# A change to a kernel

A Trainium2 kernel in Tile. Each change is traced through the code before it is run; then its result is given, and at the end why.

## The inputs

From the reference program:

~~~python
kernel_name = 'mk_prb_d2_jaxref_r4_18b752'
~~~

The reference program's inputs, by name, type and shape:

~~~text
L0_attn_x: float32 [8, 512, 256]
L0_attn_W_DKV: float32 [256, 64]
L0_attn_W_UK: float32 [64, 256]
L0_attn_W_UV: float32 [64, 256]
L0_attn_W_UQ: float32 [256, 256]
L0_attn_W_O: float32 [256, 256]
L0_ffn_w1_w: float32 [1024, 256]
L0_ffn_w1_s: float32 [1024]
L0_ffn_w2_w: float32 [1024, 256]
L0_ffn_w2_s: float32 [1024]
L0_ffn_h1_w: float32 [1024, 1024]
L0_ffn_h1_s: float32 [1024]
L0_ffn_h2_w: float32 [1024, 1024]
L0_ffn_h2_s: float32 [1024]
L0_ffn_w3_w: float32 [256, 1024]
L0_ffn_w3_s: float32 [256]
L1_attn_Wqkv: float32 [768, 256]
L1_attn_Wout: float32 [256, 256]
L1_attn_Wpos: float32 [16, 4]
L1_attn_coeffs: float32 [4, 101]
L1_ffn_controller: float32 [256, 16, 4]
L1_ffn_f1: float32 [256, 16, 4, 64]
L1_ffn_f2: float32 [16, 4, 64, 256]
L1_ffn_bias: float32 [16, 4, 64]
~~~

## The kernel

This version passes the check below. Parts that the changes do not touch are left out, as marked.

~~~python
from collections import deque
from contextlib import ExitStack
import numpy as np
import concourse.bass as bass
import concourse.tile as tile
from concourse import mybir
from concourse._compat import with_exitstack
from concourse.masks import make_identity
F32 = mybir.dt.float32
F32R = mybir.dt.float32r
I32 = mybir.dt.int32
BF16 = mybir.dt.bfloat16
AF = mybir.ActivationFunctionType
ALU = mybir.AluOpType
AX = mybir.AxisListType
PSUM = bass.MemoryType.PSUM
DRAM = bass.MemoryType.DRAM
P = 128
B, S, D = 8, 512, 256
NT = B * S // P
TPB = S // P
H, HD = 16, 16
LAT = 64
HID = 1024
NO = HID // P
NTAP, NFILT, RES = 101, 4, 128
ES, ESZ, NE = 64, 64, 16
SKEW = 896
BIG = 1e30
EPS = 1e-5
# ... lines 31 to 33 left out
C_CAUSAL = 26
C_ALL = 538
def shape_constants():
# ... lines 37 to 45 left out
    at = idx[None, :] - np.arange(NTAP)[:, None]
    ramp = np.zeros((NTAP, 2 * S), np.float32)
# ... lines 48 to 50 left out
def block_kernel(ctx: ExitStack, tc: tile.TileContext, a: dict, out: bass.AP):
    nc = tc.nc
    cpool = ctx.enter_context(tc.tile_pool(name="const", bufs=1))
    dram = ctx.enter_context(tc.tile_pool(name="dram", bufs=1, space=DRAM))
    turn = [0]
    def evacuate(dst, src):
        turn[0] ^= 1
        if turn[0]:
# ... lines 59 to 64 stand in the diff
        nc.sync.dma_start(to[b], tokens(src, b))
    def leave_x(b, dst):
        nc.sync.dma_start(tokens(dst, b), x[b])
    def tokens(src, b):
        if src.shape[1] == D:
            return src[b * S : (b + 1) * S, :].rearrange("(t p) d -> p t d", p=P)
        return src[b * P : (b + 1) * P, :].rearrange("p (t d) -> p t d", d=D)
    x1d = dram.tile([B * P, TPB * D], F32, name="x1d")
    x2d = dram.tile([B * P, TPB * D], F32, name="x2d")
# ... lines 74 to 76 left out
    xt1d = dram.tile([B * P, 2 * S], F32, name="xt1d")
    cst = cpool.tile([P, C_CAUSAL], F32, name="cst")
    nc.scalar.dma_start(cst, a["cst"][:, :C_CAUSAL])
    ident = cpool.tile([P, P], F32, name="ident")
    make_identity(nc, ident)
    def load_k(pool, name, width, eng, k=D):
        t = pool.tile([P, k // P, width], F32, name=name)
        eng.dma_start(t, a[name].rearrange("(k p) n -> p k n", p=P))
        return t
# ... lines 86 to 116 stand in the diff
        for _ in transpose_steps(srcs, dst, psum, tag, evacuate):
            pass
    def transpose_steps(srcs, dst, psum, tag, evacuate):
        for i in range(0, len(srcs), 2):
# ... lines 121 to 127 stand in the diff
                ps.rearrange("p d j q -> p d (j q)"),
            )
            yield
    ROW_M = 96
    def split(pool, ps, scale, dst, reverse, bufs):
# ... lines 133 to 143 stand in the diff
    qd1, kd1 = in_dram("qd1"), in_dram("kd1")
    ready1 = set()
    ORDERED = {
        mybir.EngineType.PE,
        mybir.EngineType.DVE,
        mybir.EngineType.Activation,
# ... lines 150 to 169 stand in the diff
            self.prp = pool("prep", 2)
            self.cnp = pool("cn", cn_bufs)
            self.stacks = []
            for i in range(stacks):
                qs = self.fixed.tile([P, 4, S], F32R, name=f"qs{i}")
                ks = self.fixed.tile([P, 4, S], F32R, name=f"ks{i}")
                self.stacks.append((qs, ks))
            self.vst = []
            for i in range(2):
                self.vst.append(self.fixed.tile([P, 4, TPB, 4, 2 * HD], F32, name=f"vst{i}"))
            self.qd, self.kd = qd, kd
# ... lines 181 to 187 stand in the diff
            self.prompt = deque()
            self.tasks = deque()
# ... lines 190 to 201 stand in the diff
                v_ps.rearrange("p j (g r e) -> p j g r e", g=4, e=HD),
            )
        def load(self, t):
            if t >= len(self.order):
                return
            b, g = self.order[t]
            assert (b, g // 2) in self.ready
            if 0 < t < len(self.stacks):
                self.clear(t)
            qs, ks = self.stacks[t % len(self.stacks)]
            rows = slice(g % 2 * 8 * HD, (g % 2 + 1) * 8 * HD)
            q = self.qd[b, g // 2][rows, :].rearrange("(r p) t -> p r t", p=2 * HD)
            k = self.kd[b, g // 2][rows, :].rearrange("(r p) t -> p r t", p=2 * HD)
            for i in range(2):
                nc.sync.dma_start(qs[32 * i : 32 * i + 32].bitcast(F32), q)
            nc.sync.dma_start(ks[0:32].bitcast(F32), k)
            nc.sync.dma_start(ks[32:48].bitcast(F32), k[16:32])
            nc.sync.dma_start(ks[48:64].bitcast(F32), k[0:16])
            least = self.work.tile([P, TPB, 4], F32, tag="least", name="least", bufs=3)
            self.jobs[t] = {"qs": qs, "ks": ks, "v": self.vst[b % len(self.vst)][:, g], "least": least, "p": {}}
        def first(self, s, r):
            t, c = divmod(s, 4)
            job = self.jobs[t]
# ... lines 225 to 231 stand in the diff
                start=True,
                stop=True,
            )
            if self.causal:
                add = self.mask[:, 384 - c * P :]
# ... lines 237 to 265 stand in the diff
            base = min(lo, 256)
            if r == 0:
                job["p"][j] = self.pts.tile([P, 4, S], F32, tag="pt", name="pt")
            pt = job["p"][j]
            pair = base == 256
# ... lines 271 to 302 stand in the diff
                    compare_op=ALU.is_ge,
                    fill=0.0,
# ... lines 305 to 313 stand in the diff
            lo = j * P if self.causal else 0
# ... lines 315 to 321 stand in the diff
                    start=(j == 0),
                    stop=(j == 3),
                )
# ... lines 325 to 348 stand in the diff
                ALU.mult,
            )
# ... lines 351 to 376 stand in the diff
                            start=(d == 0),
# ... lines 378 to 446 stand in the diff
            done()
        yield
    def prep1(b, xn, pools, psum, tag, wqkv, bufs, evacuate):
        for t in range(TPB):
            normalise(1, b, t, xn[:, t, :], xn)
            if t % 2:
# ... lines 453 to 466 stand in the diff
                yield from project(
                    pools[1],
                    psum,
                    tag,
                    [(wqkv[:, k, cols], xt[:, k, :]) for k in range(2)],
                    scale,
                    dst[b, m],
                    (lambda: ready1.add((b, m))) if kind else None,
                    not kind,
                    bufs,
                )
    vbias = dram.tile([H, 2 * S], F32, name="vbias")
    with ExitStack() as layer0:
        wpool = layer0.enter_context(tc.tile_pool(name="ffw", bufs=1))
# ... lines 481 to 496 stand in the diff
                for r in range(0, k // P, rows):
# ... lines 498 to 588 stand in the diff
                    att.keep_v(b, t, v_ps)
                    yield
            def looks_once():
                next(looks, None)
                yield
            def extra0(t):
                if t < 0:
                    fetch_x(xpool, 0, a["x"])
                    fetch_x(xpool, 1, a["x"])
                    att.tasks.append(prep0(0))
                    att.tasks.append(values0(0))
                    return
                if t % 4 == 0 and t // 4 + 1 < B:
                    att.tasks.append(prep0(t // 4 + 1))
                if t % 4 == 2 and t // 4 + 1 < B:
                    att.tasks.append(values0(t // 4 + 1))
                if t % 4 == 3 and t // 4 + 2 < B:
                    fetch_x(xpool, t // 4 + 2, a["x"])
                if t == 3:
                    att.spare.append(bias_by_distance())
                if t % 4:
                    att.prompt.append(looks_once())
            att = Attention(
# ... lines 612 to 618 stand in the diff
                None,
                wo,
# ... lines 621 to 624 left out
            with tc.manual_schedule(engines=ORDERED):
                att.run(extra0)
                assert next(looks, None) is None
        def feed_forward(fast):
            WT = F32R if fast else F32
            with ExitStack() as st:
# ... lines 631 to 634 left out
                ps_f = st.enter_context(tc.tile_pool(name="ps_f", bufs=6, space=PSUM))
                ps_o = st.enter_context(tc.tile_pool(name="ps_o", bufs=2, space=PSUM))
# ... lines 637 to 672 left out
                for b in range(B):
# ... lines 674 to 708 left out
                    for t in range(TPB):
                        rows = slice(t * P, (t + 1) * P)
                        ps = ps_o.tile([P, D], F32, tag="o", name="ffo")
# ... lines 712 to 717 left out
                assert next(ahead, None) is None
        differ = nc.values_load(flag[0:1, 0:1], min_val=0, max_val=4095)
# ... lines 720 to 723 left out
    with ExitStack() as st:
        att1 = Attention(
# ... lines 726 to 732 stand in the diff
            lambda g, r, c: bias[4 * g + r][:, c * P : c * P + S],
            None,
            lambda b: fetch_x(xpool, b, x2d),
# ... lines 736 to 738 left out
        lpool = st.enter_context(tc.tile_pool(name="l1", bufs=1))
        xpool = st.enter_context(tc.tile_pool(name="x1", bufs=1))
        bpool = st.enter_context(tc.tile_pool(name="bias", bufs=1))
        wqkv = load_k(lpool, "wqkvT", 3 * D, nc.scalar)
        wout = load_k(lpool, "woutT", D, nc.scalar)
        att1.w_out = wout
        bias = {}
        def load_bias(heads):
            for h in heads:
                bias[h] = bpool.tile([P, SKEW], F32, name=f"bias{h}")
                row = vbias[h : h + 1, 0:1]
                nc.sync.dma_start(bias[h], bass.AP(row.tensor, row.offset, [[1, P], [1, SKEW]]))
                yield
# ... lines 752 to 771 stand in the diff
                            start=(k == 0),
# ... lines 773 to 779 stand in the diff
            if t < 0:
                att1.ready = ready1
                return
            if t == 0:
                for _ in load_bias(range(4)):
                    pass
# ... lines 786 to 792 stand in the diff
            if t % 4 == 0 and t // 4 + 1 < B:
                att1.tasks.append(prep_here(t // 4 + 1))
            if t % 4 == 2 and t // 4 + 1 < B:
                att1.tasks.append(values1(t // 4 + 1))
        with tc.manual_schedule(engines=ORDERED):
            att1.run(extra1)
    NG = 64
    NP = ES // 2
    with ExitStack() as st:
        pool = lambda name, bufs, **k: st.enter_context(tc.tile_pool(name=name, bufs=bufs, **k))
# ... lines 803 to 805 left out
        ps_a = pool("ps_a", 3, space=PSUM)
        ps_b = pool("ps_b", 3, space=PSUM)
        ps_c = pool("ps_c", 2, space=PSUM)
        def fetch_xn(b):
            t = work.tile([P, TPB, D], F32, tag="xn", name="xn1")
# ... lines 811 to 813 left out
            t = work.tile([P, 2, S], F32, tag="xt", name="xt")
# ... lines 815 to 890 left out
                hi = work.tile([P, D], F32R, tag="hi", name="hi", bufs=2)
                nc.scalar.copy(hi, xn[:, t, :])
                lo = work.tile([P, D], F32R, tag="lo", name="lo", bufs=2)
# ... lines 894 to 934 left out
        NR, NH = 4, 16
# ... lines 936 to 1016 left out
    cst, ramp = shape_constants()
# ... lines 1018 to 1046 left out
    arrays, args = {}, {}
# ... lines 1048 to 1050 left out
        args[name] = nc.dram_tensor(f"in_{name}", v.shape, mybir.dt.from_np(v.dtype), kind="ExternalInput").ap()
# ... lines 1052 to 1056 left out
~~~

## The check

Each version is built for the chip and then run in the instruction-level simulator with its race detector on. The run must end, and the outputs must be finite and agree with the reference within bounds. A version can fail by a data race, a semaphore race, a deadlock, NaN or inf, wrong values, a read of memory that it has not written, or a refusal by the build. The simulator fills memory that was never written with NaN and refuses most reads of bytes that still belong to an earlier tile. Tile gives a tile its slot at its first write; tiles of one tag take their slots in the order in which the code first writes them, while other ready work may be reordered; a deadlock over slots is found when the kernel is built.

## Change 1, to the kernel above

~~~diff
--- before.py
+++ after.py
@@ -59,6 +59,49 @@
             nc.vector.tensor_copy(dst, src)
         else:
             nc.scalar.copy(dst, src)
+    clock = {"PE": 0.0, "DVE": 0.0, "ACT": 0.0, "POOL": 0.0}
+    touched = set()
+    HANDOVER = 0.3
+    def columns_of(ap):
+        n = 1
+        for d in ap.shape[1:]:
+            n *= d
+        return n
+    def takes(engine, op, out, k):
+        if engine == "PE":
+            if op == "transpose":
+                return 0.15
+            n = columns_of(k["rhs"]) * (1 if k["rhs"].dtype == F32R else 4)
+            return 0.013 + n / 2400 * (0.25 if k["lhsT"].shape[-1] == 2 * HD else 1)
+        n = columns_of(out)
+        if engine == "DVE":
+            return 0.08 + n / 960
+        if engine == "ACT":
+            return 0.45 if op == "dma_start" else 0.12 + n / 1220
+        return 0.1 if op == "dma_start" else 0.2 + n / (470 if op == "tensor_tensor" else 4700 / 4)
+    def queue(engine, cost, after=0.0):
+        clock[engine] = max(clock[engine], after) + cost
+        touched.add(engine)
+        return clock[engine]
+    class Timed:
+        def __init__(self, engine, name):
+            self.engine, self.name, self.after = engine, name, 0.0
+        def __getattr__(self, op):
+            f = getattr(self.engine, op)
+            def issue(*args, **k):
+                out = k.get("out", args[0] if args else None)
+                if op == "tensor_tensor_reduce":
+                    out = args[1]
+                queue(self.name, takes(self.name, op, out, k), self.after)
+                self.after = 0.0
+                return f(*args, **k)
+            return issue
+    T_, V_, A_, G_ = (Timed(e, n) for e, n in ((nc.tensor, "PE"), (nc.vector, "DVE"), (nc.scalar, "ACT"), (nc.gpsimd, "POOL")))
+    def evacuate_soon(dst, src):
+        if clock["DVE"] < clock["ACT"]:
+            V_.tensor_copy(dst, src)
+        else:
+            A_.copy(dst, src)
     x = {}
     def fetch_x(pool, b, src, tag="x", to=x):
         to[b] = pool.tile([P, TPB, D], F32, tag=tag, name="x")
@@ -86,31 +129,31 @@
     mv = cpool.tile([P, 2, NT, 2], F32, name="mv")
     rstd = cpool.tile([P, 2, NT], F32, name="rstd")
     power = cpool.tile([P, TPB], F32, name="power")
-    nc.gpsimd.memset(power, -0.5)
+    G_.memset(power, -0.5)
     def norm_stats(layer, b, pool):
         for _ in norm_steps(layer, b, pool):
             pass
     def norm_steps(layer, b, pool):
         for t in range(TPB):
             st = pool.tile([P, 6], F32, tag="bn", name="bn")
-            nc.vector.bn_stats(st, x[b][:, t, :])
-            nc.vector.bn_aggr(mv[:, layer, b * TPB + t, :], st)
+            V_.bn_stats(st, x[b][:, t, :])
+            V_.bn_aggr(mv[:, layer, b * TPB + t, :], st)
             if t % 2:
                 yield
         ve = pool.tile([P, TPB], F32, tag="ve", name="ve")
-        nc.vector.tensor_scalar_add(ve, mv[:, layer, b * TPB : (b + 1) * TPB, 1], EPS)
+        V_.tensor_scalar_add(ve, mv[:, layer, b * TPB : (b + 1) * TPB, 1], EPS)
         yield
         r0 = pool.tile([P, TPB], F32, tag="r0", name="r0")
-        nc.gpsimd.tensor_tensor(r0, ve, power, ALU.pow)
+        G_.tensor_tensor(r0, ve, power, ALU.pow)
         yield
         r2 = pool.tile([P, TPB], F32, tag="r2", name="r2")
-        nc.vector.tensor_mul(r2, r0, r0)
-        nc.vector.tensor_mul(r2, r2, ve)
-        nc.vector.tensor_scalar(r2, r2, -0.5, 1.5, ALU.mult, ALU.add)
-        nc.vector.tensor_mul(rstd[:, layer, b * TPB : (b + 1) * TPB], r0, r2)
+        V_.tensor_mul(r2, r0, r0)
+        V_.tensor_mul(r2, r2, ve)
+        V_.tensor_scalar(r2, r2, -0.5, 1.5, ALU.mult, ALU.add)
+        V_.tensor_mul(rstd[:, layer, b * TPB : (b + 1) * TPB], r0, r2)
     def normalise(layer, b, t, dst, src=None):
         i = b * TPB + t
-        nc.vector.tensor_scalar(
+        V_.tensor_scalar(
             dst, (x[b] if src is None else src)[:, t, :], mv[:, layer, i, 0:1], rstd[:, layer, i : i + 1], ALU.subtract, ALU.mult
         )
     def transpose_tiles(srcs, dst, psum, tag):
@@ -121,7 +164,7 @@
             ps = psum.tile([P, 2, 2, P], F32, tag=tag, name="xT_ps")
             for j in range(2):
                 for d in range(2):
-                    nc.tensor.transpose(ps[:, d, j, :], srcs[i + j][:, d * P : (d + 1) * P], ident)
+                    T_.transpose(ps[:, d, j, :], srcs[i + j][:, d * P : (d + 1) * P], ident)
             yield
             evacuate(
                 dst[:, :, i * P : (i + 2) * P],
@@ -133,11 +176,11 @@
         rows = dst.rearrange("(h l i) t -> l h i t", l=2, i=HD)
         way = slice(None, None, -1) if reverse else slice(None)
         hi = pool.tile([P, S], F32R, tag="hi", name="hi", bufs=bufs)
-        nc.scalar.activation(hi[:, way], ps, AF.Copy, scale=scale)
+        A_.activation(hi[:, way], ps, AF.Copy, scale=scale)
         nc.sync.dma_start(rows[0], hi.bitcast(F32))
         yield
         lo = pool.tile([P, S], F32R, tag="lo", name="lo", bufs=bufs)
-        nc.vector.scalar_tensor_tensor(lo[:, way], ps, scale, hi[:, way].bitcast(F32), ALU.mult, ALU.subtract)
+        V_.scalar_tensor_tensor(lo[:, way], ps, scale, hi[:, way].bitcast(F32), ALU.mult, ALU.subtract)
         nc.sync.dma_start(rows[1], lo.bitcast(F32))
     def in_dram(name):
         return {(b, m): dram.tile([2 * P, S], F32, name=f"{name}_{b}_{m}") for b in range(B) for m in range(2)}
@@ -150,20 +193,18 @@
         mybir.EngineType.Pool,
         mybir.EngineType.SP,
     }
-    def pause():
-        for _ in range(2):
-            yield
     class Attention:
-        def __init__(self, st, causal, order, lag, stacks, qd, kd, bias_of, w_out, fetch, done, cn_bufs):
-            self.when = (0, 0) if causal else (1, 1)
-            self.late = (1, 3) if causal else (2, 0)
-            self.causal, self.order, self.lag, self.bias_of = causal, order, lag, bias_of
+        def __init__(self, st, causal, order, stacks, qd, kd, bias_of, w_out, fetch, done, cn_bufs):
+            self.load_from = 0 if causal else 5
+            self.lead, self.feed = 40, 1.0
+            self.causal, self.order, self.bias_of = causal, order, bias_of
             self.w_out, self.fetch, self.done = w_out, fetch, done
             pool = lambda name, bufs, **k: st.enter_context(tc.tile_pool(name=name, bufs=bufs, **k))
             self.ps_s = pool("ps_s", 3, space=PSUM)
             self.ps_t = pool("ps_t", 2, space=PSUM)
             self.ps_c = pool("ps_c", 1, space=PSUM)
-            self.ps_m = pool("ps_m", 2, space=PSUM)
+            self.ps_m = pool("ps_m", 1, space=PSUM)
+            self.ps_k = pool("ps_k", 1, space=PSUM)
             self.fixed = pool("stacks", 1)
             self.work = pool("aw", 2)
             self.pts = pool("pts", 3)
@@ -181,7 +222,7 @@
             self.jobs = {}
             if causal:
                 self.mask = self.fixed.tile([P, S], F32, name="mask")
-                nc.scalar.dma_start(self.mask, a["cst"][:, C_CAUSAL:])
+                A_.dma_start(self.mask, a["cst"][:, C_CAUSAL:])
             self.cn, self.cnT = {}, {}
             self.ready = set()
             self.taken = set()
@@ -190,12 +231,12 @@
             self.spare = deque()
         def clear(self, i):
             qs, ks = self.stacks[i]
-            nc.gpsimd.memset(qs[64:, :, :].bitcast(F32), 0.0)
-            nc.gpsimd.memset(ks[64:, :, :].bitcast(F32), 0.0)
-            nc.gpsimd.memset(ks[ROW_M : ROW_M + 2, :, :].bitcast(F32), -1.0)
+            G_.memset(qs[64:, :, :].bitcast(F32), 0.0)
+            G_.memset(ks[64:, :, :].bitcast(F32), 0.0)
+            G_.memset(ks[ROW_M : ROW_M + 2, :, :].bitcast(F32), -1.0)
             if i < len(self.vst):
-                nc.gpsimd.memset(self.vst[i], 1.0)
-        def keep_v(self, b, t, v_ps, copy=nc.vector.tensor_copy):
+                G_.memset(self.vst[i], 1.0)
+        def keep_v(self, b, t, v_ps, copy=V_.tensor_copy):
             assert b < len(self.vst) or (b - len(self.vst), 3) in self.taken
             copy(
                 self.vst[b % len(self.vst)][:, :, t : t + 2, :, :HD].rearrange("p g j r e -> p j g r e"),
@@ -225,7 +266,7 @@
             width = (c + 1) * P if self.causal else S
             n = max(width, 256)
             ps = self.ps_s.tile([P, S], F32, tag="s", name="s_ps")
-            nc.tensor.matmul(
+            T_.matmul(
                 ps[:, :n],
                 lhsT=job["qs"][:ROW_M, r, c * P : (c + 1) * P],
                 rhs=job["ks"][:ROW_M, r, :n],
@@ -237,29 +278,32 @@
             else:
                 add = self.bias_of(self.order[t][1], r, c)
             junk = self.work.tile([P, S], F32, tag="junk", name="junk")
-            nc.vector.tensor_tensor_reduce(
+            V_.tensor_tensor_reduce(
                 junk[:, :width], ps[:, :width], add, 1.0, 3e38, ALU.add, ALU.min, job["least"][:, c, r : r + 1]
             )
         def maxima(self, t):
             job = self.jobs[t]
             parts = self.work.tile([P, 2, 4, TPB], F32R, tag="parts", name="parts")
             by_tile = parts.rearrange("p l r c -> l p c r")
-            nc.vector.tensor_copy(by_tile[0], job["least"])
-            nc.vector.tensor_tensor(by_tile[1], job["least"], by_tile[0].bitcast(F32), ALU.subtract)
-            yield
-            yield from pause()
+            V_.tensor_copy(by_tile[0], job["least"])
+            V_.tensor_tensor(by_tile[1], job["least"], by_tile[0].bitcast(F32), ALU.subtract)
+            yield
             n = 4 * TPB
             ps = self.ps_m.tile([2 * n, P], F32, tag="m", name="m_ps")
-            nc.tensor.transpose(ps, parts.rearrange("p l r c -> p (l r c)").bitcast(F32), ident)
+            T_.transpose(ps, parts.rearrange("p l r c -> p (l r c)").bitcast(F32), ident)
             yield True
             rows = self.work.tile([2 * n, P], F32R, tag="rows", name="rows")
-            nc.scalar.copy(rows, ps)
+            A_.copy(rows, ps)
             for part in range(2):
                 (nc.scalar if self.causal else nc.sync).dma_start(
                     job["qs"][ROW_M + part : ROW_M + part + 1].bitcast(F32), rows[part * n : (part + 1) * n, :].bitcast(F32)
                 )
-            yield
-        def second(self, n, r):
+            self.rows_at[t] = clock["ACT"] + 3.5
+            yield
+        def bank_at(self, v):
+            pair = self.causal and v // 4 % 4 >= 2
+            return 0.0 if pair and v % 2 else self.bank_t[0]
+        def second(self, n, r, at, exps, done_at):
             t, j = divmod(n, 4)
             job = self.jobs[t]
             lo = j * P if self.causal else 0
@@ -271,32 +315,46 @@
             if not pair or r % 2 == 0:
                 job["t"] = self.ps_t.tile([P, S], F32, tag="t", name="t_ps")
             ps = job["t"]
-            at = 256 * (1 - r % 2) if pair else 0
-            nc.tensor.matmul(
-                ps[:, base - at : S - at],
+            off = 256 * (1 - r % 2) if pair else 0
+            T_.matmul(
+                ps[:, base - off : S - off],
                 lhsT=job["ks"][:, r, j * P : (j + 1) * P],
                 rhs=job["qs"][:, r, base:],
                 start=True,
                 stop=True,
             )
+            A_.after = V_.after = at
             if not self.causal:
                 bias = self.bias_of(self.order[t][1], r, j)
                 if r == 0 or (r == 1 and n % 2):
-                    nc.vector.tensor_tensor(pt[:, r, :], ps, bias, ALU.add)
+                    V_.tensor_tensor(pt[:, r, :], ps, bias, ALU.add)
+                    free = added = clock["DVE"]
                 else:
-                    nc.scalar.copy(pt[:, r, :], ps)
-                    nc.gpsimd.tensor_tensor(pt[:, r, :], pt[:, r, :], bias, ALU.add)
+                    A_.copy(pt[:, r, :], ps)
+                    free = clock["ACT"]
+                    G_.after = free + HANDOVER
+                    G_.tensor_tensor(pt[:, r, :], pt[:, r, :], bias, ALU.add)
+                    added = clock["POOL"]
+                if r % 2:
+                    exps.append((max(added, job["added"]) + HANDOVER, n, r // 2))
+                job["added"] = added
             elif not pair:
-                nc.scalar.activation(pt[:, r, lo:], ps[:, lo:], AF.Exp, scale=-1.0)
+                A_.activation(pt[:, r, lo:], ps[:, lo:], AF.Exp, scale=-1.0)
+                free = clock["ACT"]
             elif r % 2:
-                nc.scalar.activation(
+                A_.activation(
                     pt[:, r - 1 : r + 1, lo:],
                     ps.rearrange("p (r q) -> p r q", r=2)[:, :, lo - 256 :],
                     AF.Exp,
                     scale=-1.0,
                 )
+                free = clock["ACT"]
+            A_.after = V_.after = 0.0
+            if not pair or r % 2:
+                self.bank_t = [self.bank_t[1], free + HANDOVER / 2]
             if self.causal and r == 3:
-                nc.gpsimd.affine_select(
+                G_.after = clock["ACT"] + HANDOVER
+                G_.affine_select(
                     out=pt[:, :, lo : lo + P],
                     in_=pt[:, :, lo : lo + P],
                     pattern=[[0, 4], [1, P]],
@@ -305,9 +363,12 @@
                     base=0,
                     channel_multiplier=-1,
                 )
-        def exp(self, n, half):
+                done_at[n] = clock["POOL"] + HANDOVER
+        def exp(self, n, half, done_at):
             pt = self.jobs[n // 4]["p"][n % 4][:, 2 * half : 2 * half + 2, :]
-            nc.scalar.activation(pt, pt, AF.Exp, scale=-1.0)
+            A_.activation(pt, pt, AF.Exp, scale=-1.0)
+            if half:
+                done_at[n] = clock["ACT"] + HANDOVER
         def weigh(self, n):
             t, j = divmod(n, 4)
             job = self.jobs[t]
@@ -315,7 +376,7 @@
             if j == 0:
                 job["ctx"] = self.ps_c.tile([P, S], F32, tag="c", name="ctx_ps")
             for r in range(4):
-                nc.tensor.matmul(
+                T_.matmul(
                     job["ctx"][32 * r : 32 * r + 32, lo:],
                     lhsT=job["v"][:, j, r, :],
                     rhs=job["p"][j][:, r, lo:],
@@ -325,24 +386,23 @@
         def take(self, t):
             self.taken.add(self.order[t])
             cx = self.work.tile([P, S], F32, tag="cx", name="cx", bufs=1)
-            nc.scalar.copy(cx, self.jobs.pop(t)["ctx"])
+            A_.copy(cx, self.jobs.pop(t)["ctx"])
             return self.finish(t, cx)
         def finish(self, t, cx):
             b, g = self.order[t]
             if g == 3 and self.fetch is not None:
                 self.fetch(b)
-            yield from pause()
             tp = self.ps_m.tile([P, TPB, P], F32, tag="m", name="tp_ps")
             for c in range(TPB):
-                nc.tensor.transpose(tp[:, c, :], cx[:, c * P : (c + 1) * P], ident)
+                T_.transpose(tp[:, c, :], cx[:, c * P : (c + 1) * P], ident)
             yield True
             by_head = tp.rearrange("p c (r e) -> p c r e", e=2 * HD)
             inv = self.work.tile([P, TPB, 4], F32, tag="inv", name="inv")
-            nc.vector.reciprocal(inv, by_head[:, :, :, HD])
+            V_.reciprocal(inv, by_head[:, :, :, HD])
             d, half = divmod(g, 2)
             if half == 0:
                 self.cn[b] = self.cnp.tile([P, TPB, P], F32, tag="cn", name="cn")
-            nc.vector.tensor_tensor(
+            V_.tensor_tensor(
                 self.cn[b][:, :, half * 4 * HD : (half + 1) * 4 * HD].rearrange("p c (r e) -> p c r e", e=HD),
                 by_head[:, :, :, :HD],
                 inv.unsqueeze(3).to_broadcast([P, TPB, 4, HD]),
@@ -351,26 +411,24 @@
             yield
             if half == 0:
                 return
-            yield from pause()
             cn = self.cn.pop(b)
             if d == 0:
                 self.cnT[b] = self.work.tile([P, 2, S], F32, tag="cnT", name="cnT", bufs=1)
             cnT = self.cnT[b]
             ps = self.ps_m.tile([P, S], F32, tag="m", name="ct_ps")
             for c in range(TPB):
-                nc.tensor.transpose(ps[:, c * P : (c + 1) * P], cn[:, c, :], ident)
+                T_.transpose(ps[:, c * P : (c + 1) * P], cn[:, c, :], ident)
             yield True
-            nc.scalar.copy(cnT[:, d, :] if self.causal else cnT[:, d, ::-1], ps)
+            A_.copy(cnT[:, d, :] if self.causal else cnT[:, d, ::-1], ps)
             yield
             if d == 0:
                 return
             self.cnT.pop(b)
-            yield from pause()
             for c in range(0, TPB, 2):
                 ps = self.ps_m.tile([P, 2, D], F32, tag="m", name="o_ps")
                 for i in range(2):
                     for d in range(2):
-                        nc.tensor.matmul(
+                        T_.matmul(
                             ps[:, i, :],
                             lhsT=cnT[:, d, (c + i) * P : (c + i + 1) * P],
                             rhs=self.w_out[:, d, :],
@@ -378,69 +436,134 @@
                             stop=(d == 1),
                         )
                     yield True
-                nc.vector.tensor_add(x[b][:, c : c + 2, :], x[b][:, c : c + 2, :], ps)
+                V_.tensor_add(x[b][:, c : c + 2, :], x[b][:, c : c + 2, :], ps)
                 yield
             self.done(b)
         def run(self, extra):
             jobs = len(self.order)
-            behind, urgent, held = deque(), deque(), [None]
-            def advance(queue, n=1):
-                for _ in range(n):
-                    while queue:
-                        try:
-                            next(queue[0])
-                            break
-                        except StopIteration:
-                            queue.popleft()
-            def close():
-                while held[0] or urgent or behind:
-                    queue = held[0] or urgent or behind
+            units = 16 * jobs
+            for e in clock:
+                clock[e] = 0.0
+            self.rows_at, self.stack_at, self.bank_t = {}, {}, [0.0, 0.0]
+            bank_s = [0.0] * 3
+            closing, urgent = deque(), deque()
+            ready_at = {"tasks": 0.0, "close": 0.0}
+            held = [None]
+            done_at, exps = {}, deque()
+            def piece(queue, kind):
+                while queue:
+                    touched.clear()
                     try:
-                        held[0] = queue if next(queue[0]) else None
-                        return
+                        said = next(queue[0])
                     except StopIteration:
                         queue.popleft()
-                        held[0] = None
+                        if queue is held[0]:
+                            held[0] = None
+                        continue
+                    if kind == "close":
+                        held[0] = queue if said else None
+                    ready_at[kind] = max([clock[e] for e in touched], default=0.0) + HANDOVER
+                    return True
+                return False
             extra(-1)
-            advance(self.tasks, 6)
+            piece(self.tasks, "tasks")
             self.clear(0)
-            while self.tasks:
-                advance(self.tasks)
+            while piece(self.tasks, "tasks"):
+                pass
+            for e in clock:
+                clock[e] = 0.0
+            ready_at["tasks"] = 0.0
             self.load(0)
-            after, slot = self.late
-            for n in range(-self.lag, 4 * jobs + after):
-                s = n + self.lag
-                if s < 4 * jobs and s % 4 == 0:
-                    extra(s // 4)
-                for r in range(4):
-                    if s < 4 * jobs:
-                        self.first(s, r)
-                    if 0 <= n < 4 * jobs:
-                        self.second(n, r)
-                    if not self.causal and r % 2 == 0 and 0 <= n - 1 < 4 * jobs:
-                        self.exp(n - 1, r // 2)
-                    if r == slot and 0 <= n - after < 4 * jobs:
-                        self.weigh(n - after)
-                        if (n - after) % 4 == 3:
-                            behind.append(self.take((n - after) // 4))
-                    close()
-                    if s < 4 * jobs and (s % 4, r) == self.when:
-                        if s // 4 % 4 == 3:
-                            while self.tasks:
-                                advance(self.tasks)
-                        self.load(s // 4 + 1)
-                    advance(self.prompt)
-                    advance(self.tasks or self.spare)
-                if s < 4 * jobs and s % 4 == 3:
-                    urgent.append(self.maxima(s // 4))
-            while behind or urgent:
-                close()
-            while self.spare:
-                advance(self.spare)
+            self.stack_at[0] = 0.0
+            loaded, u, v, w = 1, 0, 0, 0
+            while w < 4 * jobs or closing or urgent or self.tasks or self.spare:
+                now = clock["PE"]
+                if loaded < jobs and u >= 16 * (loaded - 1) + self.load_from and v >= 16 * (loaded - 3) and not (urgent and not self.causal):
+                    b, g = self.order[loaded]
+                    if (b, g // 2) not in self.ready:
+                        if u >= 16 * loaded - 4 and self.tasks:
+                            piece(self.tasks, "tasks")
+                            continue
+                    else:
+                        self.load(loaded)
+                        self.stack_at[loaded] = now + 6.0
+                        loaded += 1
+                while exps and exps[0][0] <= now + HANDOVER:
+                    self.exp(*exps.popleft()[1:], done_at)
+                s_at = t_at = w_at = c_at = k_at = 1e9
+                if u < units and u // 16 < loaded and u - v < self.lead:
+                    s_at = max(bank_s[u % 3], self.stack_at[u // 16])
+                if v < u and v // 16 in self.rows_at and (v % 4 or v // 4 < w + 3):
+                    t_at = max(self.rows_at[v // 16], self.bank_at(v))
+                if w < 4 * jobs and w in done_at:
+                    w_at = done_at[w]
+                closer = held[0] or urgent or closing
+                if closer:
+                    c_at = ready_at["close"]
+                worker = self.tasks or self.spare
+                if worker:
+                    k_at = ready_at["tasks"]
+                soon = now + 0.05
+                ahead = clock["DVE"] - now
+                if s_at <= soon and ahead < self.feed:
+                    do = "s"
+                elif t_at <= soon and max(clock["ACT"], clock["POOL"] - 1.0) - now < self.feed:
+                    do = "t"
+                elif c_at <= soon and urgent:
+                    do = "c"
+                elif w_at <= soon:
+                    do = "w"
+                elif c_at <= soon:
+                    do = "c"
+                elif k_at <= soon:
+                    do = "k"
+                elif s_at <= soon:
+                    do = "s"
+                elif t_at <= soon:
+                    do = "t"
+                else:
+                    nearest = min(s_at, t_at, w_at, c_at, k_at, exps[0][0] if exps else 1e9)
+                    assert nearest < 1e9, (u, v, w, loaded)
+                    clock["PE"] = max(nearest, now + 0.01)
+                    continue
+                if do == "s":
+                    if u % 16 == 0:
+                        extra(u // 16)
+                    T_.after = s_at
+                    V_.after = max(now, s_at) + 0.23 + HANDOVER
+                    self.first(u // 4, u % 4)
+                    bank_s[u % 3] = clock["DVE"] + HANDOVER / 2
+                    u += 1
+                    if u % 16 == 0:
+                        urgent.append(self.maxima(u // 16 - 1))
+                        ready_at["close"] = max(ready_at["close"], clock["DVE"])
+                    touched.clear()
+                    if self.prompt:
+                        try:
+                            next(self.prompt[0])
+                        except StopIteration:
+                            self.prompt.popleft()
+                elif do == "t":
+                    T_.after = t_at
+                    self.second(v // 4, v % 4, max(now, t_at) + 0.23 + HANDOVER, exps, done_at)
+                    v += 1
+                elif do == "w":
+                    T_.after = w_at
+                    self.weigh(w)
+                    if w % 4 == 3:
+                        A_.after = clock["PE"] + HANDOVER
+                        if not closing and not held[0]:
+                            ready_at["close"] = clock["PE"] + 2 * HANDOVER + 0.5
+                        closing.append(self.take(w // 4))
+                    w += 1
+                elif do == "c":
+                    piece(closer, "close")
+                else:
+                    piece(worker, "tasks")
     def project(pool, psum, tag, pairs, scale, dst, done=None, reverse=False, bufs=4):
         ps = psum.tile([P, S], F32, tag=tag, name="proj_ps")
         for i, (l, r) in enumerate(pairs):
-            nc.tensor.matmul(ps, lhsT=l, rhs=r, start=(i == 0), stop=(i == len(pairs) - 1))
+            T_.matmul(ps, lhsT=l, rhs=r, start=(i == 0), stop=(i == len(pairs) - 1))
             yield
         yield from split(pool, ps, scale, dst, reverse, bufs)
         if done is not None:
@@ -453,14 +576,12 @@
                 yield
         nc.sync.dma_start(tokens(xn1d, b), xn)
         yield
-        yield from pause()
         xt = pools[0].tile([P, 2, S], F32, tag="xT", name="xT")
         for i in range(0, TPB, 2):
             yield from transpose_steps(
                 [xn[:, i + j, :] for j in range(2)], xt[:, :, i * P : (i + 2) * P], psum, tag, evacuate
             )
         yield xt
-        yield from pause()
         for m in range(2):
             for kind, dst, scale in ((0, qd1, -(HD**-0.5)), (1, kd1, 1.0)):
                 cols = slice(kind * D + m * P, kind * D + (m + 1) * P)
@@ -481,16 +602,16 @@
         scales = {}
         for name in ("s1", "s2", "sh1", "sh2"):
             scales[name] = wpool.tile([P, NO], F32, name=name)
-            nc.gpsimd.dma_start(scales[name], a[name])
+            G_.dma_start(scales[name], a[name])
         s3 = wpool.tile([P, D], F32, name="s3")
-        nc.gpsimd.dma_start(s3, a["s3"].partition_broadcast(P))
+        G_.dma_start(s3, a["s3"].partition_broadcast(P))
         ffw = (("w1T", D, HID), ("w2T", D, HID), ("h1T", HID, HID), ("h2T", HID, HID), ("w3T", HID, D))
         copied = {n: dram.tile([k, w], F32, name=f"{n}_c") for n, k, w in ffw}
         somed = dram.tile([P, 1], I32, name="somed")
         flag = wpool.tile([1, 1], I32, name="flag")
         def look_at_weights(pool):
             bits = pool.tile([P, HID], I32, name="bits")
-            nc.vector.memset(bits, 0)
+            V_.memset(bits, 0)
             behind = None
             for n, k, w in ffw:
                 rows = HID // w
@@ -498,91 +619,89 @@
                     st = pool.tile([P, rows, w], F32, tag="st", name="st", bufs=2)
                     at = slice(r * P, (r + rows) * P)
                     if behind is not None:
-                        nc.vector.tensor_tensor(bits, bits, behind, ALU.bitwise_or)
+                        V_.tensor_tensor(bits, bits, behind, ALU.bitwise_or)
                     nc.sync.dma_start(st, a[n][at, :].rearrange("(k p) n -> p k n", p=P))
                     nc.sync.dma_start(copied[n][at, :], a[n][at, :])
                     behind = st.rearrange("p k n -> p (k n)").bitcast(I32)
                     yield
-            nc.vector.tensor_tensor(bits, bits, behind, ALU.bitwise_or)
+            V_.tensor_tensor(bits, bits, behind, ALU.bitwise_or)
             some = pool.tile([P, 1], I32, name="some")
-            nc.vector.tensor_single_scalar(bits, bits, 4095, ALU.bitwise_and)
-            nc.vector.tensor_reduce(some, bits, AX.X, ALU.max)
+            V_.tensor_single_scalar(bits, bits, 4095, ALU.bitwise_and)
+            V_.tensor_reduce(some, bits, AX.X, ALU.max)
             nc.sync.dma_start(somed, some)
             row = pool.tile([1, P], I32, name="row")
             nc.sync.dma_start(row, somed.rearrange("p o -> o p"))
             yield
-            nc.vector.tensor_reduce(flag, row, AX.X, ALU.max)
+            V_.tensor_reduce(flag, row, AX.X, ALU.max)
             yield
         with ExitStack() as st:
             qkvw = st.enter_context(tc.tile_pool(name="qkvw", bufs=1))
             wdkv = load_k(qkvw, "wdkv", LAT, nc.scalar)
             wuq = load_k(qkvw, "wuq", D, nc.scalar)
             wuk = qkvw.tile([LAT, D], F32, name="wuk")
-            nc.scalar.dma_start(wuk, a["wuk"])
+            A_.dma_start(wuk, a["wuk"])
             wuv = qkvw.tile([LAT, D], F32, name="wuv")
-            nc.scalar.dma_start(wuv, a["wuv"])
+            A_.dma_start(wuv, a["wuv"])
             wo = load_k(qkvw, "wo", D, nc.scalar)
             xpool = st.enter_context(tc.tile_pool(name="x0", bufs=4))
             sp = st.enter_context(tc.tile_pool(name="setup", bufs=1))
             looks = look_at_weights(sp)
             coef = sp.tile([NFILT, NTAP], F32, name="coef")
-            nc.gpsimd.dma_start(coef, a["coeffs"])
+            G_.dma_start(coef, a["coeffs"])
             wpos = sp.tile([NFILT, H], F32, name="wpos")
-            nc.gpsimd.dma_start(wpos, a["wposT"])
+            G_.dma_start(wpos, a["wposT"])
             def bias_by_distance():
-                t_ps = att.ps_m.tile([NTAP, H], F32, tag="m", name="t_ps")
-                nc.tensor.matmul(t_ps, lhsT=coef, rhs=wpos, start=True, stop=True)
+                t_ps = att.ps_k.tile([NTAP, H], F32, tag="k", name="t_ps")
+                T_.matmul(t_ps, lhsT=coef, rhs=wpos, start=True, stop=True)
                 yield
                 taps = sp.tile([NTAP, H], F32, name="taps")
-                nc.vector.tensor_scalar_mul(taps, t_ps, -1.0)
+                V_.tensor_scalar_mul(taps, t_ps, -1.0)
                 yield
                 for i in range(2):
                     half = slice(i * S, (i + 1) * S)
                     ramp = sp.tile([NTAP, S], F32, tag="ramp", name="ramp")
-                    nc.gpsimd.dma_start(ramp, a["ramp"][:, half])
-                    vb_ps = att.ps_m.tile([H, S], F32, tag="m", name="vb_ps")
-                    nc.tensor.matmul(vb_ps, lhsT=taps, rhs=ramp, start=True, stop=True)
+                    G_.dma_start(ramp, a["ramp"][:, half])
+                    vb_ps = att.ps_k.tile([H, S], F32, tag="k", name="vb_ps")
+                    T_.matmul(vb_ps, lhsT=taps, rhs=ramp, start=True, stop=True)
                     yield
                     vb = sp.tile([H, S], F32, tag="vb", name="vb")
-                    evacuate(vb, vb_ps)
-                    nc.gpsimd.dma_start(vbias[:, half], vb)
+                    evacuate_soon(vb, vb_ps)
+                    G_.dma_start(vbias[:, half], vb)
                     yield
             ckvs = {}
             def prep0(b):
-                pool, psum = att.prp, att.ps_m
+                pool, psum = att.prp, att.ps_k
                 yield from norm_steps(0, b, pool)
                 xn = [pool.tile([P, D], F32, tag="xn", name="xn", bufs=4) for _ in range(TPB)]
                 for t in range(TPB):
                     normalise(0, b, t, xn[t])
                     if t % 2:
                         yield
-                yield from pause()
                 xnT = pool.tile([P, 2, S], F32, tag="xnT", name="xnT")
                 for i in range(0, TPB, 2):
-                    yield from transpose_steps(xn[i : i + 2], xnT[:, :, i * P : (i + 2) * P], psum, "m", evacuate)
+                    yield from transpose_steps(xn[i : i + 2], xnT[:, :, i * P : (i + 2) * P], psum, "k", evacuate_soon)
                 nc.sync.dma_start(xnd[b * P : (b + 1) * P, :], xnT.rearrange("p k n -> p (k n)"))
-                yield from pause()
-                c_ps = psum.tile([LAT, S], F32, tag="m", name="c_ps")
+                c_ps = psum.tile([LAT, S], F32, tag="k", name="c_ps")
                 for k in range(2):
-                    nc.tensor.matmul(c_ps, lhsT=wdkv[:, k, :], rhs=xnT[:, k, :], start=(k == 0), stop=(k == 1))
+                    T_.matmul(c_ps, lhsT=wdkv[:, k, :], rhs=xnT[:, k, :], start=(k == 0), stop=(k == 1))
                 ckv = ckvs[b] = pool.tile([LAT, S], F32, tag="ckv", name="ckv")
                 yield
-                evacuate(ckv, c_ps)
+                evacuate_soon(ckv, c_ps)
                 yield
                 for m in range(2):
                     cols = slice(m * P, (m + 1) * P)
                     yield from project(
-                        pool, psum, "m", [(wuq[:, k, cols], xnT[:, k, :]) for k in range(2)], -(HD**-0.5), att.qd[b, m]
+                        pool, psum, "k", [(wuq[:, k, cols], xnT[:, k, :]) for k in range(2)], -(HD**-0.5), att.qd[b, m]
                     )
                     yield from project(
-                        pool, psum, "m", [(wuk[:, cols], ckv)], 1.0, att.kd[b, m], lambda: att.ready.add((b, m))
+                        pool, psum, "k", [(wuk[:, cols], ckv)], 1.0, att.kd[b, m], lambda: att.ready.add((b, m))
                     )
             def values0(b):
-                psum, ckv = att.ps_m, ckvs.pop(b)
+                psum, ckv = att.ps_k, ckvs.pop(b)
                 for t in range(0, TPB, 2):
-                    v_ps = psum.tile([P, 2, D], F32, tag="m", name="v_ps")
+                    v_ps = psum.tile([P, 2, D], F32, tag="k", name="v_ps")
                     for j in range(2):
-                        nc.tensor.matmul(
+                        T_.matmul(
                             v_ps[:, j, :], lhsT=ckv[:, (t + j) * P : (t + j + 1) * P], rhs=wuv, start=True, stop=True
                         )
                         yield
@@ -612,7 +731,6 @@
                 st,
                 True,
                 [(b, g) for b in range(B) for g in range(4)],
-                7,
                 4,
                 in_dram("qd0"),
                 in_dram("kd0"),
@@ -726,7 +844,6 @@
             st,
             False,
             [(b, g) for b in range(B) for g in range(4)],
-            6,
             4,
             qd1,
             kd1,
@@ -752,20 +869,20 @@
         xts = {}
         xtp = st.enter_context(tc.tile_pool(name="xt1", bufs=1))
         def prep_here(b):
-            for step in prep1(b, x_in.pop(b), (xtp, att1.prp), att1.ps_m, "m", wqkv, 2, nc.scalar.copy):
+            for step in prep1(b, x_in.pop(b), (xtp, att1.prp), att1.ps_k, "k", wqkv, 2, A_.copy):
                 if step is not None:
                     xts[b] = step
-                    nc.scalar.dma_start(xt1d[b * P : (b + 1) * P, :], step.rearrange("p k n -> p (k n)"))
+                    A_.dma_start(xt1d[b * P : (b + 1) * P, :], step.rearrange("p k n -> p (k n)"))
                     if b + 1 < B:
                         fetch_x(xpool, b + 1, x2d, "in", x_in)
                 yield
         def values1(b):
-            psum, xt = att1.ps_m, xts.pop(b)
+            psum, xt = att1.ps_k, xts.pop(b)
             for t in range(0, TPB, 2):
-                v_ps = psum.tile([P, 2, D], F32, tag="m", name="v_ps")
+                v_ps = psum.tile([P, 2, D], F32, tag="k", name="v_ps")
                 for j in range(2):
                     for k in range(2):
-                        nc.tensor.matmul(
+                        T_.matmul(
                             v_ps[:, j, :],
                             lhsT=xt[:, k, (t + j) * P : (t + j + 1) * P],
                             rhs=wqkv[:, k, 2 * D : 3 * D],
@@ -773,7 +890,7 @@
                             stop=(k == 1),
                         )
                     yield
-                att1.keep_v(b, t, v_ps, nc.scalar.copy)
+                att1.keep_v(b, t, v_ps, A_.copy)
                 yield
         x_in = {}
         def extra1(t):
@@ -786,7 +903,6 @@
                 xts[0] = xtp.tile([P, 2, S], F32, tag="xT", name="xT")
                 nc.sync.dma_start(xts[0].rearrange("p k n -> p (k n)"), xt1d[:P, :])
                 fetch_x(xpool, 1, x2d, "in", x_in)
-                att1.tasks.append(iter([None] * 10))
                 att1.tasks.append(values1(0))
             if t < 3:
                 att1.prompt.append(load_bias(range(4 * t + 4, 4 * t + 8)))
~~~

### Trace

1. The hunks, in diff order.
 - Hunk 1: adds Python-side `clock`, `takes`, `Timed` and the wrappers `T_`, `V_`, `A_`, `G_`, plus `evacuate_soon`. No memory of its own.
 - Norm, transpose and `split` hunks: the same calls through wrappers.
 - `Attention.__init__`: `lag` and `pause` removed; `ps_m` goes from 2 to 1 and a new `ps_k` has 1.
 - `clear`, `keep_v`, `first`: wrappers. `maxima` loses pauses and records `rows_at`.
 - `second`, `exp`: `at` is renamed `off`; `exps` and `done_at` are filled.
 - `finish`: pauses removed; tag "m" is kept.
 - `run`: replaced by a choice of s/t/w/c/k driven by `clock`.
 - Layer 0 and layer 1 tasks: tag "m" becomes "k"; `iter([None] * 10)` is removed.

2. Wrapper. `Timed.__getattr__` runs only for missing attributes, so `after`, `name` and `engine` are plain fields. Each issue ends in `return f(*args, **k)` with the arguments unchanged. `takes` on PE needs `k["rhs"]` and `k["lhsT"]`; every printed `T_.matmul` passes both by keyword, and a transpose returns earlier. `tensor_tensor_reduce` sizes itself from `args[1]`. The default `copy=V_.tensor_copy` is evaluated after `V_` exists. Each call keeps its engine, except for `evacuate_soon`, which picks DVE or ACT; both may read PSUM. No new operand form appears.

3. PSUM total: `ps_s` 3 + `ps_t` 2 + `ps_c` 1 + `ps_m` 1 + `ps_k` 1 = 8 banks. The Trainium skill's page PSUM — Partial Sum Buffer gives 8 banks of 2 KiB per partition. The widest tile, [P, 512] F32, is 2048 bytes. It fits exactly.

4. Can two users of the single `ps_m` slot interleave, so that PE waits for a read that comes later on an in-order queue? `maxima` transposes, then `yield True`; `piece` sets `held[0]`, and `closer = held[0] or urgent or closing` returns only that queue. The next piece copies `rows` and yields None, releasing the hold. In `finish`, `tp` is read by `reciprocal` and `tensor_tensor` before the plain yield; `ct_ps` is copied before it; `o_ps` holds through both `yield True`s until `tensor_add`. Appends go to the right end, so `queue[0]` remains the held generator. Closed.

5. The slot of `ps_k`. Tasks run one generator at a time, and `project` allocates, multiplies, then `split` reads twice before the next allocation. `values0` reads `v_ps` in `keep_v` before the next `v_ps`. What about `bias_by_distance` in `spare`, using the same tag? `worker = self.tasks or self.spare` switches to tasks when `extra0` appends at u = 64, 96, ... If `t_ps` were written but `taps` not yet issued, a task's transposes would wait on a DVE read queued behind that task's own evacuation. It requires an append at one of three yields out of about seven short pieces. Spare starts only when tasks are empty. The estimates do not show such a coincidence, though nothing excludes it. It stays possible.

6. Scores and stacks. Job t's tile uses `stacks[t % 4]`. `load(4)` needs `v >= 16 * (4 - 3)` = 16, so all 16 `second` calls of job 0 have been issued; `first` ran earlier. For job 31, v >= 448 covers job 27. `load(t)` also clears a new stack for t = 1 to 3 before its DMAs. In `first`, `u // 16 < loaded` guards the read. Closed.

7. `least` has 3 buffers. Job t+3 first writes at u = 16t+48. `u - v < 40` with v <= 16t until `rows_at[t]` exists stops u at 16t+40. Thus `maxima(t)` is issued first. `qs` rows 96 and 97 are written by the DMA before `rows_at[t]` admits job t's `second`. Closed.

8. `pt` has 3 buffers. r = 0 of tile n needs `v // 4 < w + 3`, so `weigh(n-3)` is already issued. `weigh` needs `done_at[w]`: causal sets it after `affine_select` at r = 3; the other layer sets it in `exp` half 1, and FIFO order puts half 0 before it. `ps_c`, one slot: after `weigh` with j = 3, `take` copies it at once, before the next j = 0. Closed.

9. `cx` has one buffer: would `take(t+1)` copy before job t's `cx` transposes? Between them lie sixteen `second` units and four weighs, several microseconds, while `ready_at["close"]` is under 2 us away. s and t yield whenever DVE or ACT runs 1.0 ahead, and DVE's causal score unit (about 0.41) is slower than PE's (about 0.16). The close gets its turn.

10. V timing: `weigh(16b)` reads `vst[b % 2]` with no explicit check that `values0(b)` ran, and `keep_v` asserts (b-2, 3) taken, i.e. w >= 16(b-1). The valid window is therefore w from 16(b-1) to 16b, four jobs. Prep starts at u = 64(b-1). With u-v near 40 and w about two tiles behind v, that is w about 16(b-1)-12. Prep has roughly 28 pieces with a handover each, perhaps 25 us against about 10 us per job, so `keep_v` lands around the window's start, with much room at its end. For b = 0 and 1 the assertion is open. In layer 1, `values1(0)` is first in the queue and `weigh(0)` needs sixteen scores, `maxima` and 3.5 us more. The late side closes; the early side is narrow but would be a deterministic build stop, and the estimates cannot place it exactly.

11. Other counts: look pieces are 2+2+8+8+2 = 22 plus 2 = 24, and t % 4 != 0 gives 24 `looks_once`, two `next` calls each within 16 per job. `load_bias` for job t+1 needs five calls within job t's 16 score issues. `xT` has one buffer; FIFO puts `values1(b)` before `prep_here(b+1)`. Closed.

12. Weighing: no certain fault was found on the printed lines. The residual risks are a slot deadlock through `spare` on `ps_k` and the tight V window. The riskiest new access is the lone `ps_m` slot, closed by `held[0] = queue if said else None`. The forecast is a pass.

Verdict before the run: it passes the check (chance of passing: 68 in 100).

### Result

The version deadlocked.

~~~text
DeadlockException: Deadlock detected!
Tile cx_1239 (needed by I-1240, InstTensorCopy from kernel.py::97) is waiting for a slot of tag 'cx' (without tag= or offset=, a tile's tag is its name) of pool 'aw' (bufs=1); all of that tag's slots are held by cx_1079.
Tile t_ps_1269 (needed by I-1270, InstMatmult from kernel.py::97) is waiting for a slot of tag 't' of pool 'ps_t' (bufs=2); all of that tag's slots are held by t_ps_1241, t_ps_1244.
If the tiles on a line above must be live at the same time, raise bufs= for their tag or give some of them another tag.
  line 1169, in kernel: with tile.TileContext(nc) as tc:
~~~

## Trying a fix

Step 9 asked about this order and closed it wrongly. `take` issues the copy into `cx`, bufs=1, on ACT; only the `tp` transposes in `finish` free `cx_1079`. The new `run` tries "s", "t" and "w" before a plain "c", `urgent` precedes `closing`, and no count bars a second `take`: step 9 trusted estimated times. So I-1240 waits on ACT, the reads that free `t_ps_1241` and `t_ps_1244` likely stand behind it, I-1270 then blocks PE, and the transposes stand behind I-1270. A repair can bar the last weigh of a job until the earlier job's transposes are issued. A second `cx` buffer would cost SBUF and only move the limit. The same slip is open in step 5: `bias_by_distance` in `spare` can be overtaken by tasks while it holds `ps_k`; the task queue keeps it whole.

~~~diff
--- before.py
+++ after.py
@@ -386,4 +386,5 @@
         def take(self, t):
             self.taken.add(self.order[t])
+            self.cx_open = True
             cx = self.work.tile([P, S], F32, tag="cx", name="cx", bufs=1)
             A_.copy(cx, self.jobs.pop(t)["ctx"])
@@ -396,4 +397,5 @@
             for c in range(TPB):
                 T_.transpose(tp[:, c, :], cx[:, c * P : (c + 1) * P], ident)
+            self.cx_open = False
             yield True
             by_head = tp.rearrange("p c (r e) -> p c r e", e=2 * HD)
@@ -446,4 +448,5 @@
                 clock[e] = 0.0
             self.rows_at, self.stack_at, self.bank_t = {}, {}, [0.0, 0.0]
+            self.cx_open = False
             bank_s = [0.0] * 3
             closing, urgent = deque(), deque()
@@ -496,5 +499,5 @@
                 if v < u and v // 16 in self.rows_at and (v % 4 or v // 4 < w + 3):
                     t_at = max(self.rows_at[v // 16], self.bank_at(v))
-                if w < 4 * jobs and w in done_at:
+                if w < 4 * jobs and w in done_at and (w % 4 < 3 or not self.cx_open):
                     w_at = done_at[w]
                 closer = held[0] or urgent or closing
@@ -725,5 +728,5 @@
                     fetch_x(xpool, t // 4 + 2, a["x"])
                 if t == 3:
-                    att.spare.append(bias_by_distance())
+                    att.tasks.append(bias_by_distance())
                 if t % 4:
                     att.prompt.append(looks_once())
~~~

The copy into `cx` now always follows the transposes that free its slot. The chooser cannot stall: while `cx_open` is set, `closing` is not empty, and "s" and "t" stop at `self.lead` and `w + 3`, so "c" gets its turn. No space is added. The new risk is timing: a later `w` could trip the assertion in `keep_v`, the narrow side of step 10, and a later weigh-side fault may have been hidden. Both look less likely than a pass. Chance of passing: 77 in 100.

The patched version passed the check.

The run confirms that no slot deadlock is left in the build and that the values agree; the patched version was not run on a chip. The guard cures the fault. It only narrows the order: a job's last weigh may wait for the earlier transposes. Moving `bias_by_distance` to `att.tasks` was not tested alone, so it is not proven needed. That move leaves `spare` without a printed append.

## Why change 1 failed

The rule is that no read that frees a slot may wait, directly or through the engines' queues, for anything that stands behind the write that needs the slot. It comes from queues that `manual_schedule` keeps in the written order plus Tile's wait for the slot. Before the change, `close()` ran once per `r`, sixteen times per job, with `urgent` only a few pieces long, so the transposes preceded the next `take`.

On a chip. The build stops while the instructions are being ordered, so no program exists and nothing reaches a chip.

The trace in hindsight. Step 9 asked the right question and closed it wrongly with "The close gets its turn". It assumed that a yield by "s" and "t" goes to closing work. It also counted one turn, although `closing` is a queue: a job with `g == 3` yields ten times in `finish`, and the next job's transposes wait behind all of its pieces. Weighs may lag `second` by up to three tiles (`v // 4 < w + 3`), so several can be ready together and be issued in a row. Estimates in `clock` protect nothing.

Step 8 closed `ps_c` because `take` copies "at once", without asking whether that copy could obtain its slot. Step 12 then named `ps_m` as the riskiest access.

Step 5's possible fault on `ps_k` is not shown by the first run, and the patched version removed the opening before a run could test it. The early assertion of step 10 did not stop the patched version, although the guard can only hold `w` back.

To carry over. When a fixed interleaving becomes a choice driven by cost estimates, check for each tag, with one buffer or more, that a condition in the code, not an estimate, keeps the reads that free a slot from waiting on anything behind the write that needs it. Issuing those reads before that write, as the guard does here, is one way.
